# A change to a kernel

A Trainium2 kernel in raw Bass. Each change is traced through the code before it is run; then its result is given, and at the end why.

## The inputs

From the reference program:

~~~python
kernel_name = 'mk_vit_tower_cls_d1_tok_img1024_r4_9b5d0f'
~~~

The reference program's inputs, by name, type and shape:

~~~text
x: float32 [32, 3, 64, 64]
cls_tok: float32 [1, 1, 256]
L0_tok_W: float32 [256, 768]
L0_tok_b: float32 [256]
L0_tok_pos_emb: float32 [16, 256]
L0_attn_Wq: float32 [256, 1024]
L0_attn_Wk: float32 [256, 256]
L0_attn_Wv: float32 [256, 256]
L0_attn_Wo: float32 [1024, 256]
L0_ffn_w_gate: float32 [1024, 256]
L0_ffn_w_up: float32 [1024, 256]
L0_ffn_w_down: float32 [256, 1024]
~~~

## The kernel

This version passes the check below. Parts that the changes do not touch are left out, as marked.

~~~python
from contextlib import ExitStack
import concourse.bass as bass
from concourse import mybir
ALU = mybir.AluOpType
ACT = mybir.ActivationFunctionType
F32 = mybir.dt.float32
BF16 = mybir.dt.bfloat16
AX_X = mybir.AxisListType.X
P = 128
B = 32
N = 16
S = N + 1
C = 256
CC = C // P
IN_FEAT = 768
FC = IN_FEAT // P
G, R, D = 4, 4, 64
HD = D // 2
INNER = 1024
IC = INNER // P
TOK = B * N
TILES = TOK // P
TI = P // N
PAIRS = TI // 2
HALF = TOK // 2
GK = G * S
EPS = 1e-5
MASKED = -1e30
# ... lines 29 to 34 stand in the diff
    with ExitStack() as ctx:
        def sb(name, shape, dt=F32):
            return ctx.enter_context(nc.sbuf_tensor(name, shape, dt))
        def sem(name):
            return ctx.enter_context(nc.semaphore(name))
        x_sb = sb("x_sb", [P, FC, TOK])
        wtok_sb = sb("wtok_sb", [P, FC, C])
        b_sb = sb("b_sb", [P, C])
        pos_sb = sb("pos_sb", [P, C])
        posb = sb("posb", [P, C])
        wq_sb = sb("wq_sb", [P, CC, R, 2, P])
        wk_sb = sb("wk_sb", [P, CC, 2, P])
        wv_sb = sb("wv_sb", [P, CC, C])
        wo_sb = sb("wo_sb", [P, 2, R, C])
        wo_sum = sb("wo_sum", [P, 2, C])
        raw = {n: sb(f"raw_{n}", [P, 2 * INNER]) for n in ("gate", "up", "down")}
        tern = {n: sb(f"tern_{n}", [P, 2 * INNER], BF16) for n in ("gate", "up", "down")}
# ... lines 52 to 55 left out
        eyeb = sb("eyeb", [P, P], BF16)
        ones = sb("ones", [P, P])
        mhalf = sb("mhalf", [P, 1])
        magic = sb("magic", [P, 2])
        h_sb = sb("h_sb", [P, TILES + 1, C])
# ... lines 61 to 63 left out
        rstd = sb("rstd", [P, TILES + 1, 2, 2])
# ... lines 65 to 70 left out
        v_sb = sb("v_sb", [P, TILES + 1, C])
        vb = sb("vb", [GK, B, C])
        vT = sb("vT", [P, 2])
        sc = sb("sc", [P, TILES, PAIRS * GK])
        ex = sb("ex", [P, TILES, PAIRS * GK])
        smax = sb("smax", [P, TILES, PAIRS * G])
        ssum = sb("ssum", [P, TILES, PAIRS * G])
        srec = sb("srec", [P, TILES, PAIRS * G])
        pT = sb("pT", [GK, 2, PAIRS * P])
        oT = sb("oT", [P, 2, 2, R, P])
        asum = sb("asum", [P, 4])
        wm = sb("wm", [P, 3])
# ... lines 83 to 88 stand in the diff
        xqT = sb("xqT", [P, 2, CC, P], BF16)
        sg = x_sb[:, 0:4, :].rearrange("p (a b) n -> p a (b n)", a=2)
        g2 = (x_sb[:, 4:6, :].rearrange("p a n -> p (a n)"),
              wtok_sb[:, 0:4, :].rearrange("p a n -> p (a n)"))
        g2m = rc[:, :, :, :].rearrange("p a j n -> p (a j n)")
        g2q = sb("g2q", [P, 2, INNER], BF16)
        g2T = sb("g2T", [P, 2, IC, P], BF16)
        o_sb = h_sb
        v_dram = nc.dram_tensor("v_scratch", [TOK + 1, C], F32, kind="Internal").ap()
        bank = [ctx.enter_context(nc.psum_tensor(f"bank{i}", [P, 512], F32)) for i in range(8)]
        bankb = [b[:, :].bitcast(BF16) for b in bank]
        ld_cls, ld_pos, ld_b, ld_eyef, ld_tab = (sem(n) for n in (
            "ld_cls", "ld_pos", "ld_b", "ld_eyef", "ld_tab"))
        ld_x = [sem(f"ld_x{c}") for c in range(FC)]
        ld_wk, ld_wv, ld_wo, ld_gate, ld_up, ld_down = (sem(n) for n in (
            "ld_wk", "ld_wv", "ld_wo", "ld_gate", "ld_up", "ld_down"))
# ... lines 105 to 111 left out
        dve_link, pool_link, act_link = sem("dve_link"), sem("pool_link"), sem("act_link")
        var_ready, rstd_ready, y_ready = sem("var_ready"), sem("rstd_ready"), sem("y_ready")
        yT_psum, yT_ready = sem("yT_psum"), sem("yT_ready")
        v_psum, v_ready = sem("v_psum"), sem("v_ready")
        kc_psum, kc_copied = sem("kc_psum"), sem("kc_copied")
        vT_psum, vT_ready = sem("vT_psum"), sem("vT_ready")
        proj_psum, proj_read, roped = sem("proj_psum"), sem("proj_read"), sem("roped")
        kcls_placed, k_rotated, k_placed = sem("kcls_placed"), sem("k_rotated"), sem("k_placed")
        abs_done, tot_psum, wm_ready, tern_ready = (sem(n) for n in (
            "abs_done", "tot_psum", "wm_ready", "tern_ready"))
        wscale_ready, lifted, rounded = sem("wscale_ready"), sem("lifted"), sem("rounded")
        wo_summed = sem("wo_summed")
        s_psum, s_read, smax_ready, shifted, exp_done = (sem(n) for n in (
            "s_psum", "s_read", "smax_ready", "shifted", "exp_done"))
        srec_ready, probs_ready, pT_psum, pT_ready = (sem(n) for n in (
            "srec_ready", "probs_ready", "pT_psum", "pT_ready"))
        o_psum, oT_ready, a_psum, h1_ready = (sem(n) for n in (
            "o_psum", "oT_ready", "a_psum", "h1_ready"))
        var2_ready, rstd2_ready, xq_ready, xqT_psum, xqT_ready = (sem(n) for n in (
            "var2_ready", "rstd2_ready", "xq_ready", "xqT_psum", "xqT_ready"))
        gu_psum, sg_ready, g2_ready, g2m_ready, g2q_ready, g2T_psum, g2T_ready = (sem(n) for n in (
            "gu_psum", "sg_ready", "g2_ready", "g2m_ready", "g2q_ready", "g2T_psum", "g2T_ready"))
        scale1_ready, scale2_ready = sem("scale1_ready"), sem("scale2_ready")
        d_psum, out_ready = sem("d_psum"), sem("out_ready")
        block = ctx.enter_context(nc.Block())
        def rows(t):
            return 1 if t == 0 else P
# ... lines 139 to 142 left out
        ALL = range(TILES + 1)
        PATCH = range(1, TILES + 1)
        @block.sync
        def _(sp):
            for c in range(FC):
                sp.dma_start(x_sb[:, c, :], xT[c]).then_inc(ld_x[c], 16)
                if c:
                    sp.dma_start(wtok_sb[:, c, :], w_tok[c]).then_inc(ld_x[c], 16)
            sp.dma_start(pos_sb[:, :], pos).then_inc(ld_pos, 16)
            sp.dma_start(wv_sb[:, :, :], wv).then_inc(ld_wv, 16)
            sp.dma_start(wk_sb[:, :, :, :], wk).then_inc(ld_wk, 16)
            sp.dma_start(cos_sb[:, :], cos_t).then_inc(ld_tab, 16)
            sp.dma_start(sin_sb[:, :], sin_t).then_inc(ld_tab, 16)
            sp.dma_start(mask_sb[:, :], mask_t).then_inc(ld_tab, 16)
            for c in range(2):
                sp.dma_start(wq_sb[:, :, 2 * c:2 * c + 2, :, :], wq[:, :, 2 * c:2 * c + 2, :, :])\
                    .then_inc(ld_wq[c], 16)
            sp.dma_start(wo_sb[:, :, :, :], wo).then_inc(ld_wo, 16)
            sp.dma_start(raw["gate"][:, :], w_gate).then_inc(ld_gate, 16)
            sp.dma_start(raw["up"][:, :], w_up).then_inc(ld_up, 16)
            sp.dma_start(raw["down"][:, :], w_down).then_inc(ld_down, 16)
            for t in ALL:
                sp.wait_ge(v_ready, t + 1)
                dst = v_dram[TOK:TOK + 1, :] if t == 0 else v_dram[(t - 1) * P:t * P, :]
                sp.dma_start(dst, v_sb[0:rows(t), t, :]).then_inc(v_stored, 16)
            sp.wait_ge(vb_zero, 2)
            sp.wait_ge(v_stored, 16 * (TILES + 1))
            vg = v_dram[0:TOK, :].rearrange("(b n) (g d) -> g n b d", n=N, g=G)
            for g in range(G):
                sp.dma_start(vb[g * S:g * S + 1, :, g * D:(g + 1) * D],
                             v_dram[TOK:TOK + 1, g * D:(g + 1) * D].unsqueeze(1)
                             .broadcast_to([1, B, D])).then_inc(vb_loaded[0], 16)
            for half in range(2):
                bs = slice(half * B // 2, (half + 1) * B // 2)
# ... lines 177 to 184 stand in the diff
                        .then_inc(stored, 16)
                else:
                    sp.dma_start(out[(t - 1) * TI:t * TI, 1:S, :], o_sb[:, t, :]).then_inc(stored, 16)
            sp.wait_ge(stored, 16 * (TILES + 1))
        @block.tensor
        def _(pe):
            def transpose_y(t):
                pe.wait_ge(y_ready, t + 1)
                if t >= 2:
                    pe.wait_ge(yT_ready, t - 1)
                n = rows(t)
                for c in range(CC):
                    last = nc.tensor.transpose(bank[4 + t % 2][:, c * P:c * P + n],
                                               y_sb[0:n, t % 2, c * P:(c + 1) * P], eyef[0:n, 0:n])
                last.then_inc(yT_psum, 1)
            def values(t):
                pe.wait_ge(yT_ready, t + 1)
                if t >= 2:
                    pe.wait_ge(v_ready, t - 1)
                if t == 3:
                    pe.wait_ge(kc_copied, 1)
                for c in range(CC):
                    last = nc.tensor.matmul(bank[6 + t % 2][0:rows(t), 0:C], yT[:, c, tcols(t)],
                                            wv_sb[:, c, :], start=c == 0, stop=c == CC - 1)
                last.then_inc(v_psum, 1)
            def project(s):
# ... lines 211 to 214 left out
                else:
                    pe.wait_ge(proj_read, s - 3)
                pe.wait_ge(yT_ready, 3 + 2 * half)
                for j in range(2):
                    for c in range(CC):
                        last = nc.tensor.matmul(bank[s % 4][:, j * HALF:(j + 1) * HALF], w[:, c, j, :],
                                                yT[:, c, half * HALF:(half + 1) * HALF],
                                                start=c == 0, stop=c == CC - 1)
                last.then_inc(proj_psum, 1)
            def scores(t):
# ... lines 225 to 233 left out
                for b in range(TI):
                    img, row = (t - 1) * TI + b, b % 2 * D
                    for j in range(2):
                        last = nc.tensor.matmul(
                            bank[4 + t % 2][row:row + D, b // 2 * GK:(b // 2 + 1) * GK],
                            qr[:, j, img, :, :].rearrange("p r n -> p (r n)"), kb[:, j, img, :],
                            start=j == 0, stop=j == 1)
                last.then_inc(s_psum, 1)
            def transpose_probs(t, free):
                pe.wait_ge(*free)
                pe.wait_ge(probs_ready, t)
                for pr in range(PAIRS):
# ... lines 246 to 264 stand in the diff
                            vb[:, (t - 1) * TI + b, gp * P:(gp + 1) * P],
                            pT[:, t % 2, b * D:(b + 1) * D], start=True, stop=True)
                    last.then_inc(o_psum, 1)
            def attend_out(t, free):
                pe.wait_ge(*free)
                if t == 0:
                    pe.wait_ge(wo_summed, 1)
                    pe.wait_ge(vT_ready, 1)
                    for gp in range(2):
                        last = nc.tensor.matmul(bank[7][0:1, 0:C], vT[:, gp:gp + 1], wo_sum[:, gp, :],
                                                start=gp == 0, stop=gp == 1)
                else:
                    for k in range(2 * R):
                        if k % R == 0:
                            pe.wait_ge(oT_ready, 2 * t - 1 + k // R)
                        last = nc.tensor.matmul(bank[7][:, 0:C], oT[:, t % 2, k // R, k % R, :],
# ... lines 281 to 346 stand in the diff
                                            wtok_sb[:, c, :], start=False, stop=c == FC - 1)
                last.then_inc(embedded, 1)
            pe.wait_ge(ld_wv, 16)
            values(0)
# ... lines 351 to 356 left out
            pe.wait_ge(v_ready, 2)
            for j in range(2):
                for c in range(CC):
                    last = nc.tensor.matmul(bank[7][:, j:j + 1], wk_sb[:, c, j, :],
                                            yT[:, c, TOK:TOK + 1], start=c == 0, stop=c == CC - 1)
            last.then_inc(kc_psum, 1)
# ... lines 363 to 369 left out
            pe.wait_ge(v_ready, 4)
            for gp in range(2):
                last = nc.tensor.transpose(bank[7][:, gp:gp + 1], v_sb[0:1, 0, gp * P:(gp + 1) * P],
                                           eyef[0:1, 0:1])
            last.then_inc(vT_psum, 1)
# ... lines 375 to 380 left out
            pe.wait_ge(vT_ready, 1)
            nc.tensor.matmul(bank[7][:, 0:3], ones[:, :], asum[:, 0:3], start=True, stop=True)\
                .then_inc(tot_psum, 1)
            scores(1)
# ... lines 385 to 426 stand in the diff
        def _(dve):
            links = [0]
            def link(ins):
                links[0] += 1
                ins.then_inc(dve_link, 1)
                dve.wait_ge(dve_link, links[0])
            def variance(t):
                n = rows(t)
                st = stats[0:n, t, 0, :]
                if t:
                    dve.wait_ge(embedded, t)
                    nc.vector.tensor_tensor(h_sb[:, t, :], bank[t - 1][:, 0:C], posb[:, :], ALU.add)\
                        .then_inc(h_ready, 1)
                    dve.wait_ge(h_ready, t)
                link(nc.vector.bn_stats(st[:, 0:6], h_sb[0:n, t, :]))
                link(nc.vector.bn_aggr(st[:, 6:8], st[:, 0:6]))
                nc.vector.tensor_scalar(rstd[0:n, t, 0, 0:1], st[:, 7:8], EPS, None, ALU.add)\
                    .then_inc(var_ready, 1)
            def norm1(t):
                n = rows(t)
                dve.wait_ge(rstd_ready, t + 1)
# ... lines 448 to 452 left out
            def rotate(s):
                dve.wait_ge(proj_psum, s + 1)
                if s >= 2 and combined(s - 2):
                    dve.wait_ge(roped, combined(s - 2))
                x = bank[s % 4][:, :].rearrange("p (a n) -> p a n", n=N)
                for dst, tab in ((rc, cos_sb), (rs, sin_sb)):
                    last = nc.vector.tensor_tensor(
                        dst[:, s % 2, :, :].rearrange("p j (b n) -> p (j b) n", n=N), x,
                        tab[:, :].unsqueeze(1).broadcast_to([P, 2 * HALF // N, N]), ALU.mult)
                last.then_inc(proj_read, 1)
                if s % (R + 1):
                    return
                half = s // (R + 1)
                dve.wait_ge(proj_read, s + 1)
                if half:
                    dve.wait_ge(k_placed, half)
                nc.vector.tensor_tensor(kr[:, 0, :], rc[:, s % 2, 0, :], rs[:, s % 2, 1, :],
                                        ALU.subtract)
                nc.vector.tensor_tensor(kr[:, 1, :], rs[:, s % 2, 0, :], rc[:, s % 2, 1, :],
                                        ALU.add).then_inc(k_rotated, 1)
            def mask_scores(t):
                dve.wait_ge(s_psum, t)
                v = sc[:, t - 1, :].rearrange("p (a k) -> p a k", k=S)
                nc.vector.tensor_tensor(
                    v, bank[4 + t % 2][:, 0:PAIRS * GK].rearrange("p (a k) -> p a k", k=S),
                    mask_sb[:, :].unsqueeze(1).broadcast_to([P, PAIRS * G, S]), ALU.add)\
                    .then_inc(s_read, 1)
                dve.wait_ge(s_read, t)
                nc.vector.tensor_reduce(smax[:, t - 1, :], v, AX_X, ALU.max).then_inc(smax_ready, 1)
            def sum_exps(t):
                dve.wait_ge(exp_done, t)
                link(nc.vector.tensor_reduce(ssum[:, t - 1, :],
# ... lines 485 to 547 stand in the diff
            def clip(i, half):
                v = tern[("gate", "up", "down")[i]][:, half * INNER:(half + 1) * INNER]
                dve.wait_ge(rounded, 2 * i + half + 1)
                nc.vector.tensor_scalar(v, v, 1.0, -1.0, ALU.min, ALU.max).then_inc(tern_ready, 1)
            nc.vector.memset(ones[:, :], 1.0).then_inc(ones_ready, 1)
            nc.vector.memset(mhalf[:, :], -0.5).then_inc(const_ready, 1)
            dve.wait_ge(ld_eyef, 16)
            nc.vector.tensor_copy(eyeb[:, :], eyef[:, :]).then_inc(const_ready, 1)
# ... lines 556 to 561 left out
            link(nc.vector.tensor_tensor(posb[:, :], pos_sb[:, :], b_sb[:, :], ALU.add))
# ... lines 563 to 573 left out
            nc.vector.tensor_copy(kcls[:, :], bank[7][:, 0:2]).then_inc(kc_copied, 1)
# ... lines 575 to 577 left out
            for j in range(2):
                for g in range(G):
                    ps = slice(g * HD, (g + 1) * HD)
                    last = nc.vector.tensor_copy(kb[ps, j, :, g * S],
                                                 kcls[ps, j:j + 1].broadcast_to([HD, B]))
            last.then_inc(kcls_placed, 1)
            rotate(2)
            dve.wait_ge(vT_psum, 1)
            nc.vector.tensor_copy(vT[:, :], bank[7][:, 0:2]).then_inc(vT_ready, 1)
            rotate(3)
            rotate(4)
            rotate(5)
            rotate(6)
            dve.wait_ge(tot_psum, 1)
            nc.vector.tensor_scalar(wm[:, :], bank[7][:, 0:3], 1.0 / (C * INNER), 1e-5,
                                    ALU.mult, ALU.max).then_inc(wm_ready, 1)
            dve.wait_ge(wm_ready, 1)
            nc.vector.reciprocal(wscale[:, :], wm[:, :]).then_inc(wscale_ready, 1)
# ... lines 596 to 634 stand in the diff
        def _(act):
            def copy_yT(t):
                act.wait_ge(yT_psum, t + 1)
                nc.scalar.copy(yT[:, :, tcols(t)],
                               bank[4 + t % 2][:, 0:C].rearrange("p (c n) -> p c n", c=CC)[:, :, 0:rows(t)])\
                    .then_inc(yT_ready, 1)
            def copy_v(t):
                act.wait_ge(v_psum, t + 1)
                nc.scalar.copy(v_sb[0:rows(t), t, :], bank[6 + t % 2][0:rows(t), 0:C])\
                    .then_inc(v_ready, 1)
            def place_keys(half):
                act.wait_ge(kb_zero, 1)
                act.wait_ge(k_rotated, half + 1)
                bs = slice(half * B // 2, (half + 1) * B // 2)
                for j in range(2):
                    for g in range(G):
                        ps = slice(g * HD, (g + 1) * HD)
# ... lines 652 to 669 stand in the diff
                    .then_inc(exp_done, 1)
            def copy_pT(t):
                act.wait_ge(pT_psum, t)
                if t >= 3:
                    act.wait_ge(o_psum, t - 2)
# ... lines 675 to 724 stand in the diff
            act.dma_start(b_sb[:, :], tok_b.broadcast_to([P, C])).then_inc(ld_b, 16)
            copy_yT(0)
            copy_v(0)
# ... lines 728 to 736 left out
            for i, (name, s) in enumerate((("gate", ld_gate), ("up", ld_up), ("down", ld_down))):
                act.wait_ge(s, 16)
                nc.scalar.activation(tern[name][:, :], raw[name][:, :], ACT.Abs,
                                     accum_out=asum[:, i:i + 1]).then_inc(abs_done, 1)
            place_keys(1)
# ... lines 742 to 782 stand in the diff
                half, r = divmod(s, R + 1)
                pool.wait_ge(proj_read, s + 1)
                a, b = rc[:, s % 2, :, :], rs[:, s % 2, :, :]
                bs = slice(half * B // 2, (half + 1) * B // 2)
                for j, left, right, op in ((0, a[:, 0, :], b[:, 1, :], ALU.subtract),
                                           (1, b[:, 0, :], a[:, 1, :], ALU.add)):
                    last = nc.gpsimd.tensor_tensor(
                        qr[:, j, bs, r - 1, :], left.rearrange("p (b n) -> p b n", n=N),
                        right.rearrange("p (b n) -> p b n", n=N), op)
                last.then_inc(roped, 1)
# ... lines 793 to 798 left out
            def normalise(t):
                pool.wait_ge(srec_ready, t)
                v = ex[:, t - 1, :].rearrange("p (a k) -> p a k", k=S)
# ... lines 802 to 850 stand in the diff
    import numpy as np
    inv = (1.0 / np.float32(10000.0) ** (np.arange(0, D, 2, dtype=np.float32) / np.float32(D)))
    ang = np.arange(1, S, dtype=np.float32)[None, :] * inv.astype(np.float32)[:, None]
# ... lines 854 to 859 left out
def kernel(**inputs):
# ... lines 861 to 865 left out
    lay = {
        "xT": a["x"].reshape(B, 3, 4, ps, 4, ps).transpose(1, 3, 5, 0, 2, 4).reshape(FC, P, TOK),
        "w_tok": a["L0_tok_W"].T.reshape(FC, P, C),
# ... lines 869 to 892 left out
~~~

## The check

Each version is built for the chip and then run in the instruction-level simulator with its race detector on. The run must end, and the outputs must be finite and agree with the reference within bounds. A version can fail by a data race, a semaphore race, a deadlock, NaN or inf, wrong values, a read of memory that it has not written, or a refusal by the build. The simulator fills memory that was never written with NaN and refuses most reads of bytes that still belong to an earlier tile.

## Change 1, to the kernel above

~~~diff
--- before.py
+++ after.py
@@ -29,6 +29,8 @@
 MAGIC = 1.5 * 2.0 ** 23
 QMAX = 127.0
 SCALE = float(D) ** -0.5
+ORDER = (1, 2, 0, 3, 4)
+BY_TILE = 3
 WARM = 9
 def build(nc, xT, w_tok, tok_b, pos, cls_tok, wq, wk, wv, wo, w_gate, w_up, w_down,
           cos_t, sin_t, mask_t, eye_f, out):
@@ -83,6 +85,7 @@
         wscale = sb("wscale", [P, 3])
         wdq = sb("wdq", [P, 3])
         q1 = sb("q1", [P, TILES + 1, 8])
+        gmax = sb("gmax", [P, TILES + 1, 2])
         dx = sb("dx", [P, 2, C])
         xm = sb("xm", [P, 2, C])
         xq = sb("xq", [P, 2, C], BF16)
@@ -177,8 +180,8 @@
                 for g in range(G):
                     sp.dma_start(vb[g * S + 1:(g + 1) * S, bs, g * D:(g + 1) * D],
                                  vg[g, :, bs, :]).then_inc(vb_loaded[1 + half], 16)
-            for t in ALL:
-                sp.wait_ge(out_ready, t + 1)
+            for k, t in enumerate(ORDER):
+                sp.wait_ge(out_ready, k + 1)
                 if t == 0:
                     sp.dma_start(out[:, 0:1, :].rearrange("b s c -> s b c"),
                                  o_sb[0:1, 0, :].unsqueeze(1).broadcast_to([1, B, C]))\
@@ -246,19 +249,19 @@
                     last = nc.tensor.transpose(bank[6][0:GK, pr * P:(pr + 1) * P],
                                                ex[:, t - 1, pr * GK:(pr + 1) * GK], eyef[:, :])
                 last.then_inc(pT_psum, 1)
-            def mix(t):
+            def mix(t, xq_before=0):
+                if xq_before:
+                    pe.wait_ge(xqT_ready, xq_before)
                 pe.wait_ge(pT_ready, t)
                 if t == 1:
                     pe.wait_ge(vb_loaded[0], 16 * G)
                 if t % 2:
                     pe.wait_ge(vb_loaded[1 + t // 2], 16 * G)
-                if t == 1:
-                    pe.wait_ge(proj_read, 10)
-                else:
-                    pe.wait_ge(oT_ready, 2 * t - 2)
-                if t >= 2:
-                    pe.wait_ge(xqT_ready, t - 1)
                 for gp in range(2):
+                    if t == 1:
+                        pe.wait_ge(proj_read, 9 + gp)
+                    else:
+                        pe.wait_ge(oT_ready, 2 * t - 3 + gp)
                     for b in range(TI):
                         last = nc.tensor.matmul(
                             bank[gp][:, b * D:(b + 1) * D],
@@ -281,66 +284,66 @@
                                                 wo_sb[:, k // R, k % R, :],
                                                 start=k == 0, stop=k == 2 * R - 1)
                 last.then_inc(a_psum, 1)
-            def transpose_xq(t):
-                pe.wait_ge(oT_ready, 2 * min(t + 1, TILES))
-                if t == TILES:
-                    pe.wait_ge(xqT_ready, t)
-                pe.wait_ge(xq_ready, t + 1)
-                n = rows(t)
+            def transpose_xq(k, free):
+                pe.wait_ge(*free)
+                pe.wait_ge(xq_ready, k + 1)
+                n = rows(ORDER[k])
                 for c in range(CC):
                     last = nc.tensor.transpose(bankb[0][:, c * P:c * P + n],
-                                               xq[0:n, t % 2, c * P:(c + 1) * P], eyeb[0:n, 0:n])
+                                               xq[0:n, k % 2, c * P:(c + 1) * P], eyeb[0:n, 0:n])
                 last.then_inc(xqT_psum, 1)
-            def gate_up(t):
-                pe.wait_ge(xqT_ready, t + 1)
-                if t == 0:
+            def gate_up(k):
+                n = rows(ORDER[k])
+                pe.wait_ge(xqT_ready, k + 1)
+                if k == 0:
                     pe.wait_ge(proj_read, 8)
                     pe.wait_ge(tern_ready, 4)
                 for half in range(2):
-                    if t:
-                        pe.wait_ge(g2_ready, 2 * t + half - 1)
+                    if k:
+                        pe.wait_ge(g2_ready, 2 * k + half - 1)
                     elif half:
                         pe.wait_ge(s_read, TILES)
                     for i, name in enumerate(("gate", "up")):
                         for c in range(CC):
                             col = c * INNER + half * 512
-                            last = nc.tensor.matmul(bank[2 + 2 * half + i][0:rows(t), :],
-                                                    xqT[:, t % 2, c, 0:rows(t)],
+                            last = nc.tensor.matmul(bank[2 + 2 * half + i][0:n, :],
+                                                    xqT[:, k % 2, c, 0:n],
                                                     tern[name][:, col:col + 512],
                                                     start=c == 0, stop=c == CC - 1)
                     last.then_inc(gu_psum, 1)
-            def transpose_g2(t, free):
+            def transpose_g2(k, free):
                 pe.wait_ge(*free)
-                n = rows(t)
+                n = rows(ORDER[k])
                 for half in range(2):
-                    pe.wait_ge(g2q_ready, 2 * t + half + 1)
+                    pe.wait_ge(g2q_ready, 2 * k + half + 1)
                     for c in range(half * IC // 2, (half + 1) * IC // 2):
                         last = nc.tensor.transpose(bankb[6][:, c * P:c * P + n],
-                                                   g2q[0:n, t % 2, c * P:(c + 1) * P], eyeb[0:n, 0:n])
-                last.then_inc(g2T_psum, 1)
-            def down(t, free):
+                                                   g2q[0:n, k % 2, c * P:(c + 1) * P], eyeb[0:n, 0:n])
+                    last.then_inc(g2T_psum, 1)
+            def down(k, free):
                 pe.wait_ge(*free)
-                if t == 0:
+                n = rows(ORDER[k])
+                if k == 0:
                     pe.wait_ge(tern_ready, 6)
                 for c in range(IC):
                     if c % (IC // 2) == 0:
-                        pe.wait_ge(g2T_ready, 2 * t + 1 + c // (IC // 2))
-                    last = nc.tensor.matmul(bank[7][0:rows(t), 0:C], g2T[:, t % 2, c, 0:rows(t)],
+                        pe.wait_ge(g2T_ready, 2 * k + 1 + c // (IC // 2))
+                    last = nc.tensor.matmul(bank[7][0:n, 0:C], g2T[:, k % 2, c, 0:n],
                                             tern["down"][:, c * C:(c + 1) * C],
                                             start=c == 0, stop=c == IC - 1)
                 last.then_inc(d_psum, 1)
             pe.wait_ge(ones_ready, 1)
             for _ in range(WARM):
                 nc.tensor.matmul(bank[7][:, 0:P], ones[:, :], ones[:, :], start=True, stop=True)
-            pe.wait_ge(ld_eyef, 16)
-            transpose_y(0)
-            for c in range(FC - 2):
+            for c in range(FC - BY_TILE):
                 pe.wait_ge(ld_x[c], 32)
                 for t in PATCH:
                     nc.tensor.matmul(bank[t - 1][:, 0:C], x_sb[:, c, tcols(t)], wtok_sb[:, c, :],
                                      start=c == 0, stop=False)
+            pe.wait_ge(ld_eyef, 16)
+            transpose_y(0)
             for t in PATCH:
-                for c in range(FC - 2, FC):
+                for c in range(FC - BY_TILE, FC):
                     if t == 1:
                         pe.wait_ge(ld_x[c], 32)
                     last = nc.tensor.matmul(bank[t - 1][:, 0:C], x_sb[:, c, tcols(t)],
@@ -385,42 +388,42 @@
             project(7)
             scores(2)
             project(8)
+            transpose_probs(1, (v_ready, TILES + 1))
             project(9)
-            transpose_probs(1, (v_ready, TILES + 1))
+            mix(1)
             scores(3)
-            mix(1)
-            attend_out(0, (wm_ready, 1))
+            transpose_probs(2, (pT_ready, 1))
+            pe.wait_ge(ld_wo, 16)
+            attend_out(1, (wm_ready, 1))
             scores(4)
-            pe.wait_ge(ld_wo, 16)
+            mix(2)
             pe.wait_ge(const_ready, 4)
-            attend_out(1, (h1_ready, 1))
-            transpose_xq(0)
+            transpose_xq(0, (oT_ready, 3))
+            attend_out(2, (h1_ready, 1))
             gate_up(0)
-            transpose_probs(2, (pT_ready, 1))
-            mix(2)
-            attend_out(2, (h1_ready, 2))
-            transpose_xq(1)
-            transpose_g2(0, (pT_ready, 2))
+            transpose_probs(3, (pT_ready, 2))
+            attend_out(0, (h1_ready, 2))
+            transpose_xq(1, (xqT_ready, 1))
+            mix(3, xq_before=2)
+            transpose_g2(0, (pT_ready, 3))
+            attend_out(3, (h1_ready, 3))
             gate_up(1)
-            transpose_probs(3, (g2T_ready, 2))
-            down(0, (h1_ready, 3))
-            mix(3)
-            attend_out(3, (out_ready, 1))
-            transpose_xq(2)
-            transpose_g2(1, (pT_ready, 3))
+            transpose_xq(2, (oT_ready, 5))
+            down(0, (h1_ready, 4))
+            transpose_probs(4, (g2T_ready, 2))
+            mix(4, xq_before=3)
             gate_up(2)
-            transpose_probs(4, (g2T_ready, 4))
-            down(1, (h1_ready, 4))
-            mix(4)
+            transpose_g2(1, (pT_ready, 4))
+            transpose_xq(3, (oT_ready, 7))
+            down(1, (out_ready, 1))
+            gate_up(3)
+            transpose_g2(2, (g2T_ready, 4))
             attend_out(4, (out_ready, 2))
-            transpose_xq(3)
-            transpose_g2(2, (pT_ready, 4))
-            gate_up(3)
             down(2, (h1_ready, 5))
-            transpose_xq(4)
             transpose_g2(3, (g2T_ready, 6))
+            down(3, (out_ready, 3))
+            transpose_xq(4, (xqT_ready, 4))
             gate_up(4)
-            down(3, (out_ready, 3))
             transpose_g2(4, (g2T_ready, 8))
             down(4, (out_ready, 4))
         @block.vector
@@ -485,63 +488,68 @@
                                              ex[:, t - 1, :].rearrange("p (a k) -> p a k", k=S),
                                              AX_X, ALU.add))
                 nc.vector.reciprocal(srec[:, t - 1, :], ssum[:, t - 1, :]).then_inc(srec_ready, 1)
-            def norm2(t):
+            def norm2(k):
+                t = ORDER[k]
                 n = rows(t)
                 st = stats[0:n, t, 1, :]
                 z = q1[0:n, t, :]
-                dve.wait_ge(a_psum, t + 1)
+                dve.wait_ge(a_psum, k + 1)
                 nc.vector.tensor_tensor(h_sb[0:n, t, :], bank[7][0:n, 0:C], h_sb[0:n, t, :], ALU.add)\
                     .then_inc(h1_ready, 1)
-                dve.wait_ge(h1_ready, t + 1)
+                dve.wait_ge(h1_ready, k + 1)
                 link(nc.vector.bn_stats(st[:, 0:6], h_sb[0:n, t, :]))
                 link(nc.vector.bn_aggr(st[:, 6:8], st[:, 0:6]))
                 nc.vector.tensor_scalar(rstd[0:n, t, 1, 0:1], st[:, 7:8], EPS, None, ALU.add)\
                     .then_inc(var2_ready, 1)
-                link(nc.vector.tensor_scalar(dx[0:n, t % 2, :], h_sb[0:n, t, :], st[:, 6:7], None,
+                link(nc.vector.tensor_scalar(dx[0:n, k % 2, :], h_sb[0:n, t, :], st[:, 6:7], None,
                                              ALU.subtract))
-                link(nc.vector.tensor_reduce(z[:, 0:1], dx[0:n, t % 2, :], AX_X, ALU.max,
+                link(nc.vector.tensor_reduce(z[:, 0:1], dx[0:n, k % 2, :], AX_X, ALU.max,
                                              apply_absolute_value=True))
-                dve.wait_ge(rstd2_ready, t + 1)
+                dve.wait_ge(rstd2_ready, k + 1)
                 r = rstd[0:n, t, 1, 1:2]
                 link(nc.vector.tensor_scalar(z[:, 1:2], z[:, 0:1], r, 1e-5, ALU.mult, ALU.max))
                 link(nc.vector.reciprocal(z[:, 2:3], z[:, 1:2]))
                 link(nc.vector.tensor_scalar(z[:, 3:4], z[:, 2:3], QMAX, r, ALU.mult, ALU.mult))
-                link(nc.vector.tensor_scalar(xm[0:n, t % 2, :], dx[0:n, t % 2, :], z[:, 3:4], MAGIC,
+                link(nc.vector.tensor_scalar(xm[0:n, k % 2, :], dx[0:n, k % 2, :], z[:, 3:4], MAGIC,
                                              ALU.mult, ALU.add))
-                if t >= 2:
-                    dve.wait_ge(xqT_psum, t - 1)
-                nc.vector.tensor_scalar(xq[0:n, t % 2, :], xm[0:n, t % 2, :], -MAGIC, None, ALU.add)\
+                if k >= 2:
+                    dve.wait_ge(xqT_psum, k - 1)
+                nc.vector.tensor_scalar(xq[0:n, k % 2, :], xm[0:n, k % 2, :], -MAGIC, None, ALU.add)\
                     .then_inc(xq_ready, 1)
                 nc.vector.tensor_scalar(z[:, 4:5], z[:, 1:2], wdq[0:n, 0:1], None, ALU.mult)
                 nc.vector.tensor_scalar(z[:, 5:6], z[:, 1:2], wdq[0:n, 1:2], None, ALU.mult)\
                     .then_inc(scale1_ready, 1)
-            def gate_product(t):
-                n = rows(t)
-                if t >= 2:
-                    dve.wait_ge(lifted, 6 + 2 * t - 2)
+            def gate_product(k):
+                n = rows(ORDER[k])
+                if k >= 2:
+                    dve.wait_ge(lifted, 6 + 2 * k - 2)
                 for half in range(2):
-                    dve.wait_ge(gu_psum, 2 * t + half + 1)
-                    dve.wait_ge(sg_ready, 2 * t + half + 1)
-                    nc.vector.tensor_tensor(g2[t % 2][0:n, half * 512:(half + 1) * 512],
-                                            bank[3 + 2 * half][0:n, :],
-                                            sg[0:n, t % 2, half * 512:(half + 1) * 512], ALU.mult)\
+                    dve.wait_ge(gu_psum, 2 * k + half + 1)
+                    dve.wait_ge(sg_ready, 2 * k + half + 1)
+                    g = g2[k % 2][0:n, half * 512:(half + 1) * 512]
+                    nc.vector.tensor_tensor(g, bank[3 + 2 * half][0:n, :],
+                                            sg[0:n, k % 2, half * 512:(half + 1) * 512], ALU.mult)\
                         .then_inc(g2_ready, 1)
-            def product_scale(t):
+                    dve.wait_ge(g2_ready, 2 * k + half + 1)
+                    last = nc.vector.tensor_reduce(gmax[0:n, k, half:half + 1], g, AX_X, ALU.max,
+                                                   apply_absolute_value=True)
+                link(last)
+            def product_scale(k):
+                t = ORDER[k]
                 n = rows(t)
                 z = q1[0:n, t, :]
                 z5 = z[:, 5:6]
-                dve.wait_ge(g2_ready, 2 * t + 2)
-                dve.wait_ge(scale1_ready, t + 1)
-                link(nc.vector.tensor_reduce(z[:, 0:1], g2[t % 2][0:n, :], AX_X, ALU.max,
-                                             apply_absolute_value=True))
+                dve.wait_ge(scale1_ready, k + 1)
+                link(nc.vector.tensor_tensor(z[:, 0:1], gmax[0:n, k, 0:1], gmax[0:n, k, 1:2], ALU.max))
                 link(nc.vector.tensor_scalar(z[:, 6:7], z[:, 0:1], z5, 1e-5, ALU.mult, ALU.max))
                 link(nc.vector.reciprocal(z[:, 2:3], z[:, 6:7]))
                 nc.vector.tensor_scalar(z[:, 3:4], z[:, 2:3], QMAX, z5, ALU.mult, ALU.mult)\
                     .then_inc(scale2_ready, 1)
                 link(nc.vector.tensor_scalar(z[:, 7:8], z[:, 6:7], wdq[0:n, 2:3], None, ALU.mult))
-            def finish(t):
+            def finish(k):
+                t = ORDER[k]
                 n = rows(t)
-                dve.wait_ge(d_psum, t + 1)
+                dve.wait_ge(d_psum, k + 1)
                 nc.vector.scalar_tensor_tensor(out=o_sb[0:n, t, :], in0=bank[7][0:n, 0:C],
                                                scalar=q1[0:n, t, 7:8], in1=h_sb[0:n, t, :],
                                                op0=ALU.mult, op1=ALU.add).then_inc(out_ready, 1)
@@ -596,39 +604,44 @@
             link(nc.vector.tensor_scalar(wdq[:, :], wm[:, :], 1.0 / QMAX, None, ALU.mult))
             mask_scores(1)
             rotate(7)
+            sum_exps(1)
+            mask_scores(2)
+            rotate(8)
             clip(0, 0)
-            mask_scores(2)
-            sum_exps(1)
-            rotate(8)
-            clip(0, 1)
             rotate(9)
             sum_exps(2)
+            clip(0, 1)
+            dve.wait_ge(ld_wo, 16)
+            link(nc.vector.tensor_tensor(wo_sum[:, :, :], wo_sb[:, :, 0, :], wo_sb[:, :, 1, :], ALU.add))
+            link(nc.vector.tensor_tensor(wo_sum[:, :, :], wo_sum[:, :, :], wo_sb[:, :, 2, :], ALU.add))
+            nc.vector.tensor_tensor(wo_sum[:, :, :], wo_sum[:, :, :], wo_sb[:, :, 3, :], ALU.add)\
+                .then_inc(wo_summed, 1)
+            mask_scores(3)
             clip(1, 0)
+            sum_exps(3)
             clip(1, 1)
-            mask_scores(3)
             norm2(0)
+            mask_scores(4)
             clip(2, 0)
-            mask_scores(4)
+            sum_exps(4)
             clip(2, 1)
-            sum_exps(3)
-            sum_exps(4)
             norm2(1)
             gate_product(0)
             product_scale(0)
             norm2(2)
+            norm2(3)
             gate_product(1)
+            product_scale(1)
             finish(0)
-            product_scale(1)
-            norm2(3)
             gate_product(2)
+            product_scale(2)
             finish(1)
-            product_scale(2)
+            gate_product(3)
+            product_scale(3)
             norm2(4)
-            gate_product(3)
             finish(2)
-            product_scale(3)
+            finish(3)
             gate_product(4)
-            finish(3)
             product_scale(4)
             finish(4)
         @block.scalar
@@ -652,18 +665,16 @@
                         last = nc.scalar.copy(kb[ps, j, bs, g * S + 1:(g + 1) * S],
                                               kr[ps, j, :].rearrange("p (b n) -> p b n", n=N))
                 last.then_inc(k_placed, 1)
-            def round_weights(i):
+            def lift_weights(i, half):
+                v = raw[("gate", "up", "down")[i]][:, half * INNER:(half + 1) * INNER]
+                nc.scalar.activation(v, v, ACT.Identity, scale=wscale[:, i:i + 1], bias=magic[:, 0:1])\
+                    .then_inc(lifted, 1)
+            def round_weights(i, half):
                 name = ("gate", "up", "down")[i]
-                for half in range(2):
-                    cols = slice(half * INNER, (half + 1) * INNER)
-                    nc.scalar.activation(raw[name][:, cols], raw[name][:, cols], ACT.Identity,
-                                         scale=wscale[:, i:i + 1], bias=magic[:, 0:1])\
-                        .then_inc(lifted, 1)
-                for half in range(2):
-                    cols = slice(half * INNER, (half + 1) * INNER)
-                    act.wait_ge(lifted, 2 * i + half + 1)
-                    nc.scalar.activation(tern[name][:, cols], raw[name][:, cols], ACT.Identity,
-                                         bias=magic[:, 1:2]).then_inc(rounded, 1)
+                cols = slice(half * INNER, (half + 1) * INNER)
+                act.wait_ge(lifted, 2 * i + half + 1)
+                nc.scalar.activation(tern[name][:, cols], raw[name][:, cols], ACT.Identity,
+                                     bias=magic[:, 1:2]).then_inc(rounded, 1)
             def exps(t):
                 act.wait_ge(shifted, t)
                 nc.scalar.activation(ex[:, t - 1, :], sc[:, t - 1, :], ACT.Exp, scale=SCALE)\
@@ -675,50 +686,51 @@
                 nc.scalar.copy(pT[:, t % 2, :], bank[6][0:GK, :]).then_inc(pT_ready, 1)
             def copy_oT(t):
                 if t >= 3:
-                    act.wait_ge(a_psum, t - 1)
+                    act.wait_ge(a_psum, ORDER.index(t - 2) + 1)
                 for gp in range(2):
                     act.wait_ge(o_psum, 2 * t - 1 + gp)
                     nc.scalar.copy(
                         oT[:, t % 2, gp, :, :].rearrange("p r (b n) -> p b r n", n=N),
                         bank[gp][:, :].rearrange("p (b r n) -> p b r n", r=R, n=N))\
                         .then_inc(oT_ready, 1)
-            def copy_xqT(t):
-                act.wait_ge(xqT_psum, t + 1)
-                if t >= 2:
-                    act.wait_ge(gu_psum, 2 * t - 2)
+            def copy_xqT(k):
+                act.wait_ge(xqT_psum, k + 1)
+                if k >= 2:
+                    act.wait_ge(gu_psum, 2 * k - 2)
+                n = rows(ORDER[k])
+                v = bankb[0][:, 0:C].rearrange("p (c n) -> p c n", c=CC)
+                nc.scalar.copy(xqT[:, k % 2, :, 0:n], v[:, :, 0:n]).then_inc(xqT_ready, 1)
+            def silu(k):
+                t = ORDER[k]
                 n = rows(t)
-                nc.scalar.copy(xqT[:, t % 2, :, 0:n],
-                               bankb[0][:, 0:C].rearrange("p (c n) -> p c n", c=CC)[:, :, 0:n])\
-                    .then_inc(xqT_ready, 1)
-            def silu(t):
-                n = rows(t)
-                act.wait_ge(scale1_ready, t + 1)
+                act.wait_ge(scale1_ready, k + 1)
                 for half in range(2):
-                    act.wait_ge(gu_psum, 2 * t + half + 1)
-                    if t >= 2:
-                        act.wait_ge(g2_ready, 2 * t + half - 3)
-                    nc.scalar.activation(sg[0:n, t % 2, half * 512:(half + 1) * 512],
+                    act.wait_ge(gu_psum, 2 * k + half + 1)
+                    if k >= 2:
+                        act.wait_ge(g2_ready, 2 * k + half - 3)
+                    nc.scalar.activation(sg[0:n, k % 2, half * 512:(half + 1) * 512],
                                          bank[2 + 2 * half][0:n, :], ACT.Silu,
                                          scale=q1[0:n, t, 4:5]).then_inc(sg_ready, 1)
-            def lift_product(t):
+            def lift_product(k):
+                t = ORDER[k]
                 n = rows(t)
-                act.wait_ge(scale2_ready, t + 1)
+                act.wait_ge(scale2_ready, k + 1)
                 for half in range(2):
                     cols = slice(half * 512, (half + 1) * 512)
-                    if t:
-                        act.wait_ge(g2q_ready, 2 * t + half - 1)
-                    nc.scalar.activation(g2m[0:n, cols], g2[t % 2][0:n, cols], ACT.Identity,
+                    if k:
+                        act.wait_ge(g2q_ready, 2 * k + half - 1)
+                    nc.scalar.activation(g2m[0:n, cols], g2[k % 2][0:n, cols], ACT.Identity,
                                          scale=q1[0:n, t, 3:4], bias=magic[0:n, 0:1])\
                         .then_inc(lifted, 1)
-            def copy_g2T(t):
-                act.wait_ge(g2T_psum, t + 1)
-                if t >= 2:
-                    act.wait_ge(d_psum, t - 1)
-                n = rows(t)
+            def copy_g2T(k):
+                if k >= 2:
+                    act.wait_ge(d_psum, k - 1)
+                n = rows(ORDER[k])
                 v = bankb[6].rearrange("p (c n) -> p c n", c=IC)
                 for half in range(2):
                     cs = slice(half * IC // 2, (half + 1) * IC // 2)
-                    nc.scalar.copy(g2T[:, t % 2, cs, 0:n], v[:, cs, 0:n]).then_inc(g2T_ready, 1)
+                    act.wait_ge(g2T_psum, 2 * k + half + 1)
+                    nc.scalar.copy(g2T[:, k % 2, cs, 0:n], v[:, cs, 0:n]).then_inc(g2T_ready, 1)
             act.dma_start(wtok_sb[:, 0, :], w_tok[0]).then_inc(ld_x[0], 16)
             act.dma_start(eyef[:, :], eye_f).then_inc(ld_eyef, 16)
             act.dma_start(h_sb[0:1, 0, :], cls_tok).then_inc(ld_cls, 16)
@@ -742,41 +754,55 @@
             act.wait_ge(const_ready, 4)
             act.wait_ge(wscale_ready, 1)
             act.wait_ge(abs_done, 3)
-            round_weights(0)
+            lift_weights(0, 0)
             exps(1)
-            round_weights(1)
+            lift_weights(0, 1)
+            round_weights(0, 0)
+            round_weights(0, 1)
+            copy_pT(1)
             exps(2)
-            copy_pT(1)
-            round_weights(2)
+            lift_weights(1, 0)
+            lift_weights(1, 1)
             copy_oT(1)
+            round_weights(1, 0)
             exps(3)
+            copy_pT(2)
+            round_weights(1, 1)
+            lift_weights(2, 0)
+            lift_weights(2, 1)
             exps(4)
+            copy_oT(2)
+            round_weights(2, 0)
+            round_weights(2, 1)
             copy_xqT(0)
             silu(0)
-            copy_pT(2)
-            copy_oT(2)
+            copy_pT(3)
+            copy_xqT(1)
+            copy_oT(3)
             lift_product(0)
-            for t in range(2, TILES):
-                copy_xqT(t - 1)
-                copy_g2T(t - 2)
-                silu(t - 1)
-                copy_pT(t + 1)
-                copy_oT(t + 1)
-                lift_product(t - 1)
+            copy_g2T(0)
+            silu(1)
+            copy_xqT(2)
+            copy_pT(4)
+            copy_oT(4)
+            lift_product(1)
+            silu(2)
+            copy_g2T(1)
             copy_xqT(3)
+            lift_product(2)
+            silu(3)
             copy_g2T(2)
-            silu(3)
             lift_product(3)
+            copy_g2T(3)
             copy_xqT(4)
-            copy_g2T(3)
             silu(4)
             lift_product(4)
             copy_g2T(4)
         @block.gpsimd
         def _(pool):
-            def inv_std(t, i, ready, done):
+            def inv_std(t, i, ready, done, k):
                 n = rows(t)
-                pool.wait_ge(ready, t + 1)
+                pool.wait_ge(ready, k + 1)
                 nc.gpsimd.tensor_tensor(rstd[0:n, t, i, 1:2], rstd[0:n, t, i, 0:1], mhalf[0:n, :],
                                         ALU.pow).then_inc(done, 1)
             def combine(s):
@@ -802,49 +828,46 @@
                 nc.gpsimd.tensor_tensor(v, v, srec[:, t - 1, :].unsqueeze(2)
                                         .broadcast_to([P, PAIRS * G, S]), ALU.mult)\
                     .then_inc(probs_ready, 1)
-            def round_product(t):
-                n = rows(t)
-                if t >= 2:
-                    pool.wait_ge(g2T_psum, t - 1)
+            def inv_std2(k):
+                inv_std(ORDER[k], 1, var2_ready, rstd2_ready, k)
+            def round_product(k):
+                n = rows(ORDER[k])
                 for half in range(2):
                     cols = slice(half * 512, (half + 1) * 512)
-                    pool.wait_ge(lifted, 6 + 2 * t + half + 1)
-                    nc.gpsimd.tensor_scalar(g2q[0:n, t % 2, cols], g2m[0:n, cols], 1.0, -MAGIC,
+                    if k >= 2:
+                        pool.wait_ge(g2T_psum, 2 * k + half - 3)
+                    pool.wait_ge(lifted, 6 + 2 * k + half + 1)
+                    nc.gpsimd.tensor_scalar(g2q[0:n, k % 2, cols], g2m[0:n, cols], 1.0, -MAGIC,
                                             ALU.mult, ALU.add).then_inc(g2q_ready, 1)
             nc.gpsimd.memset(kb[:, :, :, :], 0.0).then_inc(kb_zero, 1)
             nc.gpsimd.memset(magic[:, 0:1], MAGIC).then_inc(const_ready, 1)
             nc.gpsimd.memset(magic[:, 1:2], -MAGIC).then_inc(const_ready, 1)
             pool.wait_ge(const_ready, 4)
-            inv_std(0, 0, var_ready, rstd_ready)
+            inv_std(0, 0, var_ready, rstd_ready, 0)
             nc.gpsimd.memset(vb[:, B // 2:B, :], 0.0).then_inc(vb_zero, 1)
             for t in PATCH:
-                inv_std(t, 0, var_ready, rstd_ready)
-            for s in (1, 2, 3, 4, 6, 7):
+                inv_std(t, 0, var_ready, rstd_ready, t)
+            for s in (1, 2, 3, 4, 6):
                 combine(s)
             shift(1)
+            combine(7)
+            normalise(1)
             shift(2)
-            normalise(1)
             combine(8)
             combine(9)
             normalise(2)
-            pool.wait_ge(ld_wo, 16)
-            steps = 0
-            for a, b in ((wo_sb[:, :, 0, :], wo_sb[:, :, 1, :]), (wo_sum, wo_sb[:, :, 2, :]),
-                         (wo_sum, wo_sb[:, :, 3, :])):
-                if steps:
-                    pool.wait_ge(pool_link, steps)
-                ins = nc.gpsimd.tensor_tensor(wo_sum[:, :, :], a[:, :, :], b[:, :, :], ALU.add)
-                steps += 1
-                ins.then_inc(pool_link if steps < 3 else wo_summed, 1)
             shift(3)
-            inv_std(0, 1, var2_ready, rstd2_ready)
+            normalise(3)
+            inv_std2(0)
             shift(4)
-            normalise(3)
             normalise(4)
-            inv_std(1, 1, var2_ready, rstd2_ready)
-            for t in range(2, TILES + 1):
-                round_product(t - 2)
-                inv_std(t, 1, var2_ready, rstd2_ready)
+            inv_std2(1)
+            inv_std2(2)
+            round_product(0)
+            inv_std2(3)
+            round_product(1)
+            round_product(2)
+            inv_std2(4)
             round_product(3)
             round_product(4)
 def shape_constants():
~~~

### Trace

1. Hunks in order.
- `ORDER = (1, 2, 0, 3, 4)` and `BY_TILE = 3` are added; `gmax` is [P, 5, 2].
- The SP stores follow `ORDER`, waiting `out_ready >= k + 1`.
- `mix` waits per `gp` on `proj_read` or `oT_ready`, plus `xq_before`; banks 0, 1.
- `transpose_xq`, `gate_up`, `transpose_g2`, `down` are indexed by `k`. `transpose_xq` takes `free`. `g2T_psum` is incremented once per half; `bankb[6]`.
- The embedding loop is split at `FC - BY_TILE`; `transpose_y(0)` moves behind it.
- The TensorE schedule is reordered.
- `norm2`, `gate_product`, `product_scale`, `finish` use `k`; the maximum goes through `gmax`.
- The `wo_sum` adds move from GpSimd to VectorE; the VectorE schedule is reordered.
- `round_weights` splits into `lift_weights` and `round_weights`.
- `copy_oT` waits on `a_psum` via `ORDER.index`; `copy_g2T` waits on `g2T_psum` per half.
- The ScalarE and GpSimd schedules are reordered; `round_product` waits `g2T_psum >= 2k + half - 3`.

2. Embedding. Chunks 0 to 2 run across banks 0 to 3 with `start=c == 0`; chunks 3 to 5 run per tile, tile 1 waiting `ld_x[c] >= 32`. `transpose_y(0)` writes bank 4, outside those open groups. It needs `y_ready >= 1`, from the class row loaded by DMA, not from `embedded`. No cycle arises here.

3. `bankb[6]` geometry. It is one bank viewed as bf16: 1024 columns, 2 KiB. `transpose_g2` writes `bankb[6][:, c * P:c * P + n]`. Half 0 is c = 0..3, columns 0..511; half 1 is c = 4..7, columns 512..1023. Both halves lie in bank 6 on all 128 partitions, since the output partitions are the 128 columns of the `g2q` slice.

4. What orders `copy_g2T` half 0 against the transposes of half 1? Before the change `last.then_inc(g2T_psum, 1)` sat after both halves, so the copy began after all eight transposes. Now, for k = 0:
- TensorE waits `g2q_ready >= 1`, issues four transposes, `g2T_psum` = 1.
- TensorE waits `g2q_ready >= 2` and issues four more transposes into bank 6, `g2T_psum` = 2.
- ScalarE runs `act.wait_ge(g2T_psum, 2 * k + half + 1)` with value 1 and reads `v[:, 0:4, 0:n]` from bank 6.

The TensorE waits for half 1 are `free` = `(pT_ready, 3)` and `g2q_ready >= 2`. Neither names `g2T_ready`.

5. Can `g2q_ready >= 2` imply the copy has finished? It comes from `round_product(0)` half 1, which waits `lifted >= 8`, raised by `lift_product(0)` half 1. On ScalarE, `lift_product(0)` precedes `copy_g2T(0)`, so that chain does not pass through the copy. In the other direction the copy's waits are `g2T_psum >= 1` only (k < 2 has no `d_psum` wait). The preceding lifts wait on `scale2_ready` alone at k = 0. So ScalarE's read of columns 0..511 and TensorE's write of columns 512..1023 of bank 6 are unordered.

6. Does that count, with disjoint bytes? The Trainium skill, "PSUM — Partial Sum Buffer", states that a TensorE write and a ScalarE read in one bank and quadrant collide even at different columns, and that PSUM must be guarded by bank and quadrant rather than address. All four quadrants are shared here. The missing edge exists on every schedule. It recurs at k = 2 (`g2T_psum` 5, then 6; the extra wait is `d_psum >= 1`) and at k = 4 (9, then 10). This is a PSUM bank conflict, first met at `transpose_g2(0)`.

7. Is something met earlier? Bank 0. `transpose_xq(0, (oT_ready, 3))`: `copy_oT(2)` gp 0 reads bank 0 and raises `oT_ready` to 3; gp 1 reads bank 1. Value 3 frees bank 0. `transpose_xq(1)` waits `xqT_ready >= 1`. `mix(3, xq_before=2)` waits for `copy_xqT(1)`, and `oT_ready >= 3`, then 4 for bank 1. `transpose_xq(2)` waits `oT_ready >= 5`, raised after `mix(3)`. `mix(4)` waits `xqT_ready >= 3`, `oT_ready >= 5` and 6. `transpose_xq(3)` waits 7, `transpose_xq(4)` waits `xqT_ready >= 4`. `mix(1)` waits `proj_read >= 9` for bank 0 (`project(8)`) and 10 for bank 1 (`project(9)`). Every reuse has its wait.

8. Bank 7. `attend_out` is issued for t = 1, 2, 0, 3, 4, equal to `ORDER`, so `a_psum` = k + 1 matches `norm2(k)`. The frees are `wm_ready` 1, `h1_ready` 1, 2, 3, then `down(0)` on `h1_ready >= 4`, `down(1)` on `out_ready >= 1`, `attend_out(4)` on `out_ready >= 2`, `down(2)` on `h1_ready >= 5`, `down(3)` on 3, `down(4)` on 4. Each names the reader of the previous content. `copy_oT(3)` waits `a_psum >= 1` and `copy_oT(4)` waits 2, the readers of slots 1 and 0.

9. Bank 6 reuse between users. `transpose_probs(2)` waits `pT_ready >= 1`, `(3)` waits 2, `transpose_g2(0)` waits 3, `transpose_probs(4)` waits `g2T_ready >= 2`, `transpose_g2(1)` waits `pT_ready >= 4`, then `g2T_ready` 4, 6, 8. These close; only the inner split of step 4 stays open.

10. Deadlock before the conflict? `transpose_xq(0)` needs `copy_oT(2)` and `norm2(0)`. ScalarE reaches `copy_oT(2)` through `exps(4)`, needing `shift(4)`, `mask_scores(4)` and `scores(4)`, all earlier on TensorE. `norm2(0)` needs `inv_std2(0)`, which follows `normalise(3)`, `sum_exps(3)`, `exps(3)`. `exps(3)` precedes `copy_pT(2)` and needs `mask_scores(3)`, reachable after `clip(0, 1)`. `gate_up(0)` needs `tern_ready >= 4` from `clip(1, 1)`, ahead of `norm2(0)`. `lift_product(0)` needs `product_scale(0)`, after `norm2(1)` and `gate_product(0)`; ScalarE first passes `copy_oT(3)`, needing `mix(3)`, issued before `transpose_g2(0)`. `round_product(0)` follows `inv_std2(2)`, needing `norm2(2)` and `attend_out(0)`, also earlier. The run reaches `transpose_g2(0)`. The waits inside `scores` and `shift` are left out.

11. Counters. `lifted` takes six weight increments in order (0,0) to (2,1), matching `2 * i + half + 1`, then the product lifts from 7. `rounded` follows the same order for `clip`. `round_product(2)` half 0 waits `g2T_psum >= 1`, the read of that slot half by `transpose_g2(0)`.

12. New VectorE work. `gmax[0:n, k, half]` is written by the two reduces, each after `dve.wait_ge(g2_ready, ...)`; `link(last)` precedes the read in `product_scale(k)`, on a queue the same PSUM page calls strict FIFO. The `wo_sum` adds wait `ld_wo >= 16`, are chained by `link`, use fp32 SBUF operands from partition 0, and raise `wo_summed` for `attend_out(0)`. `gmax` adds 40 bytes per partition.

13. Weighing. Steps 7 to 12 show no earlier fault in the printed lines. The unordered ScalarE read and TensorE write of bank 6 (steps 4 to 6) is present on every schedule and comes first at k = 0. The remaining doubt is whether the detector tracks whole banks; the check lists bank conflicts among data races. The forecast is failure by a PSUM bank conflict on bank 6.

Verdict before the run: it fails with a data race (chance of passing: 7 in 100).

### Result

The version failed with a data race.

~~~text
PsumBankConflict: PSUM bank conflict (core 0): PE WRITE(bank6) and the earlier Activation READ(bank6) both use PSUM bank 6, partitions 0-31, and nothing orders them: the earlier instruction is Activation instruction #65 and engine PE is only synchronized with Activation instructions through #64.
Prior Instruction I-1217 : ACT TensorCopy wait:S[g2T_psum]>=1 out=[dt.bfloat16@g2T_set:[[2048, 128], [1, 512]]] in=[dt.bfloat16@bank6_set:[[1024, 128], [1, 512]]]  update:S[g2T_ready]++1
Current Instruction I-477 :  PE Matmult wait:S[g2q_ready]>=2 out=[dt.bfloat16@bank6_set+512:[[1024, 128], [1, 128]]] in=[dt.bfloat16@eyeb_set:[[128, 128], [1, 128]], dt.bfloat16@g2q_set+512:[[2048, 128], [1, 128]]] start_tensor_calc=True stop_tensor_calc=True is_transpose=True tile_size=(128, 128) tile_position=(0, 0) 
~~~

## Trying a fix

Steps 4 to 6 found this. PE I-477 writes `bank6` from column 512, half 1 of `transpose_g2(0)`, after `g2q_ready>=2`; Activation I-1217 reads columns 0 to 511 after `g2T_psum>=1`. TensorE must wait `g2T_ready >= 2k + 1` before half 1.

~~~diff
--- before.py
+++ after.py
@@ -317,4 +317,6 @@
                 for half in range(2):
                     pe.wait_ge(g2q_ready, 2 * k + half + 1)
+                    if half:
+                        pe.wait_ge(g2T_ready, 2 * k + 1)
                     for c in range(half * IC // 2, (half + 1) * IC // 2):
                         last = nc.tensor.transpose(bankb[6][:, c * P:c * P + n],
~~~

Half 1 now starts after the half 0 copy for every `k`, and the per-half signals stay. The new risk is a cycle. Before `copy_g2T(k)`, ScalarE passes only `copy_oT`, `copy_xqT`, `silu` and lifts whose TensorE producers stand before `transpose_g2(k)`; for example `silu(3)` needs `gate_up(3)`. The half 0 copy itself needs only `g2T_psum >= 2k + 1` and an older `d_psum`. A later fault that the first one hid remains the main doubt. Chance of passing: 88 in 100.

The patched version passed the check.

The pass confirms that ordering half 1 of `transpose_g2` behind the half 0 copy cures the fault for every `k`; it was not run on a chip. It gives up the overlap of that copy with the half 1 transposes, which the shared bank forbids, and keeps the per-half counts. The forecast says ScalarE "passes only" four kinds of call: `copy_pT` and earlier `copy_g2T` calls stand there too, with their TensorE producers also issued earlier, and so do, further back, calls such as `exps` and `round_weights`. The reader could be held instead: with `act.wait_ge(g2T_psum, 2 * k + 2)` before the half 0 copy, `copy_g2T` would again start after all eight transposes.

## Why change 1 failed

The deciding rule is in the Trainium skill, "PSUM — Partial Sum Buffer": two engines may not use one bank and quadrant at once, even at different columns. In the passing kernel the single increment after all eight transposes kept the copy behind the last write to the bank.

A chip would be harmed whenever the two accesses overlap: that page reports a collision error and mostly wrong data for the colliding reader (not run here).

The trace in hindsight. Steps 4 to 6 decided it. Step 6 lists the recurrence at k = 2 and 4 but leaves out k = 1 and 3, where the same edge is missing. Step 13 is false in one clause: the check as printed names a data race but does not list bank conflicts, and only the result shows that one is counted so. Step 10 is loose in one: of the three it calls earlier on TensorE, only `scores(4)` runs there, while `shift(4)` is on GpSimd and `mask_scores(4)` on VectorE. Step 10 rested partly on the left-out waits in `scores` and `shift`; the run reached `transpose_g2(0)`, which settles that no deadlock comes earlier. Step 13's doubt is settled too: the detector reports by bank and partitions, with disjoint columns. The trace named no second fault, and the patched version, which adds one wait in `transpose_g2`, passed.

To carry over. When a PSUM producer's completion increment is split so that a reader starts on the first part, check whether the producer's remaining writes land in the same bank and quadrant. Disjoint columns do not separate them; the reader must wait for the last of those writes to that bank and quadrant, or the writer for the read.
